# A change to a kernel

A Trainium2 kernel in raw Bass. Each change is traced through the code before it is run; then its result is given, and at the end why.

## The inputs

From the reference program:

~~~python
kernel_name = 'mk_xattn_seq_d1_seqx_r2_4e2fd5'
_drawn_inputs = setup_inputs
def setup_inputs(seed: int=0):
    np.random.seed(seed)
    _w = jnp.asarray
    def _rec_inputs():
        import jax
        import jax.numpy as jnp
        _rk = jax.random.key(seed)
        x = 7.22e-05 + 1 * jax.random.normal(jax.random.fold_in(_rk, 1), (32, 512, 512), jnp.float32)
        _lenS = 512 - jax.random.randint(jax.random.fold_in(_rk, 7), (32,), 0, max(1, 512 // 4) + 1, jnp.int32)
        _lenS2 = 512 - jax.random.randint(jax.random.fold_in(_rk, 8), (32,), 0, max(1, 512 // 4) + 1, jnp.int32)
        _ctx_1024P = jax.random.normal(jax.random.fold_in(_rk, 11), (32, 16, 512), jnp.float32)
        _ctx_1024c = jax.random.dirichlet(jax.random.fold_in(_rk, 511), 0.3 * jnp.ones((16,), jnp.float32), (32, 512))
        _ctx_1024t = jnp.einsum('bsk,bkd->bsd', _ctx_1024c, _ctx_1024P)
        _ctx_1024t = _ctx_1024t * jax.lax.rsqrt(jnp.mean(jnp.square(_ctx_1024t)) + 1e-12) * 0.953939
        ctx_1024 = 4.13588e-05 + 0.999923 * (_ctx_1024t + 0.3 * jax.random.normal(jax.random.fold_in(_rk, 611), (32, 512, 512), jnp.float32))
        return (x, ctx_1024)
    x, ctx_1024 = _rec_inputs()
    def _L0_xattn_setup():
        import jax, jax.numpy as jnp
        import numpy as np
        NH = 16
        key = jax.random.key(seed)
        ks = jax.random.split(key, 5)
        B, N, D = (4, 1024, 512)
        return {'tgt': jax.random.normal(ks[0], (B, N, D), dtype=jnp.float32), 'memory': jax.random.normal(ks[1], (B, N, D), dtype=jnp.float32), 'Wq': jax.random.normal(ks[2], (D, D), dtype=jnp.float32) * (1.0 / np.sqrt(D)), 'Wk': jax.random.normal(ks[3], (D, D), dtype=jnp.float32) * (1.0 / np.sqrt(D)), 'Wv': jax.random.normal(ks[4], (D, D), dtype=jnp.float32) * (1.0 / np.sqrt(D))}
    _L0_xattn_all = _L0_xattn_setup()
    _L0_xattn_in = {k: v for k, v in _L0_xattn_all.items() if k in ('Wq', 'Wk', 'Wv')}
    del _L0_xattn_all
    return {'x': x, 'ctx_1024': ctx_1024, 'L0_xattn_Wq': _L0_xattn_in['Wq'], 'L0_xattn_Wk': _L0_xattn_in['Wk'], 'L0_xattn_Wv': _L0_xattn_in['Wv']}
def setup_inputs(seed=0):
    import zlib
    import numpy as np
    out = dict(_drawn_inputs(seed))
    spreads = {}
    factors = {}
    for name, (base, spread) in spreads.items():
        noise = np.random.default_rng([zlib.crc32(name.encode()), seed]).standard_normal(out[name].shape)
        drawn = base * np.exp(spread * noise) if base else spread * noise
        out[name] = jnp.asarray(drawn.astype(out[name].dtype))
    for name, factor in factors.items():
        out[name] = (out[name] * factor).astype(out[name].dtype)
    return out
~~~

## The kernel

This version passes the check below. Lines that stand in the diff are not repeated here, as marked.

~~~python
from contextlib import ExitStack
import concourse.bass as bass
from concourse import mybir
F32 = mybir.dt.float32
F32R = mybir.dt.float32r
ALU = mybir.AluOpType
ACT = mybir.ActivationFunctionType
AX_X = mybir.AxisListType.X
P = 128
HEADS = 16
DK = 32
HPG = P // DK
BPG = 4
def cross_attention_add(nc, x, ctx, wq, wk, wv, out):
    B, N, D = x.shape
    T = N // P
    C = D // P
    HG = HEADS // HPG
# ... lines 19 to 28 stand in the diff
    HI, LO = 0, 1
    PASSES = ((HI, HI), (HI, LO), (LO, HI))
    DVE_GROUPS = (0, 2, 4, 6)
    POOL_GROUPS = (1, 3, 5, 7)
    assert T == 4 and C == 4 and HG == 4 and N == 512 and D == HEADS * DK
    x_rows = x.rearrange("b (j p) d -> p j b d", p=P)
    out_rows = out.rearrange("b (j p) d -> p j b d", p=P)
    with ExitStack() as stack:
        def sb(name, shape, dtype=F32, where=stack):
            return where.enter_context(nc.sbuf_tensor(name, shape, dtype))
# ... lines 39 to 65 stand in the diff
        row_sum = sb("row_sum", [P, HEADS])
        recip = sb("recip", [P, HEADS])
        bank = stack.enter_context(nc.psum_tensor("bank", [P, 8, 512], F32))
# ... lines 69 to 77 stand in the diff
        ident_ready, q_zeroed = sem("ident_ready"), sem("q_zeroed")
        bank_filled, dve_evacuated, act_evacuated = sem("bank_filled"), sem("dve_evacuated"), sem("act_evacuated")
        q_hi_ready, q_lo_ready = sem("q_hi_ready"), sem("q_lo_ready")
        scores_ready, max_ready, exp_ready = sem("scores_ready"), sem("max_ready"), sem("exp_ready")
        transposed, probs_t_ready = sem("transposed"), sem("probs_t_ready")
# ... lines 83 to 136 stand in the diff
            return slice(half * HALF, (half + 1) * HALF) if isinstance(j, int) and j == 0 else slice(0, D)
        def x_slot(j, g, cols=slice(0, D)):
# ... lines 139 to 159 stand in the diff
                sp.dma_start(out_rows[:, j, g * BPG:(g + 1) * BPG, cols], x_slot(j, g, cols)).then_inc(stored[g], 16)
            def reload(j, g):
# ... lines 162 to 191 stand in the diff
                    store(j, g)
                    if g - LAG >= 1:
                        reload(j, g - LAG)
                for g in range(G - LAG, G):
                    reload(j, g)
            with sp.Fori(2, T) as j:
                for g in range(G):
                    store(j, g)
            for g in range(G):
                sp.wait_ge(stored[g], (unit(T - 1) + 1) * 16)
        @block.gpsimd
        def _(pool):
            nc.gpsimd.memset(ident[:, :], 0.0).then_inc(ident_ready, 1)
            pool.wait_ge(ident_ready, 1)
            nc.gpsimd.affine_select(out=ident[:, :], in_=ident[:, :], compare_op=ALU.not_equal, fill=1.0, base=0,
                                    pattern=[[-1, P]], channel_multiplier=1).then_inc(ident_ready, 1)
            nc.gpsimd.memset(q_diag[:, :, :, :].bitcast(F32), 0.0).then_inc(q_zeroed, 1)
            def add_unit(j, half=1):
                cols = unit_cols(j, half)
                pool.wait_ge(att_ready, unit(j, half) + 1)
                for g in POOL_GROUPS:
                    pool.wait_ge(loaded[g], (j + 1) * 16)
                    xs = x_slot(j, g, cols)
                    a = att[:, cols]
                    nc.gpsimd.tensor_tensor(xs, xs, a.unsqueeze(1).to_broadcast([P, BPG, a.shape[1]]),
                                            ALU.add).then_inc(added[g], 1)
            add_unit(0, 0)
            add_unit(0, 1)
            with pool.Fori(1, T) as j:
                add_unit(j)
# ... lines 222 to 263 stand in the diff
                if h % HPG == 0:
                    pe.wait_ge(q_lo_ready, j * HG + g + 1)
                for a, b in PASSES:
                    last = mm(bank[:, h % S_BANKS, :], q_diag[:, a, h % Q_SLOTS, :], k_t[:, b, g, :],
                              start=((a, b) == PASSES[0]), stop=((a, b) == PASSES[-1]))
                last.then_inc(scores_ready, 1)
            def weigh_values(j, g):
                pe.wait_ge(probs_t_ready, j * HEADS + (g + 1) * HPG)
                if not (isinstance(j, int) and j == 0 and g == 0):
                    pe.wait_ge(att_t_ready, j * HG + g)
                for t in range(T):
                    for i in range(HPG):
                        h = g * HPG + i
                        last = mm(att_t_ps[i * DK:(i + 1) * DK, g, :], v[:, t, h * DK:(h + 1) * DK],
                                  probs_t[:, h % PT_SLOTS, t, :], start=(t == 0), stop=(t == T - 1),
                                  tile_position=(0, i * DK))
                last.then_inc(att_t_summed, 1)
            def turn_back(j, groups, half=1):
                pe.wait_ge(att_t_ready, j * HG + groups.stop)
                if not (isinstance(j, int) and unit(j, half) == 0):
                    pe.wait_ge(added[DVE_GROUPS[-1]], unit(j, half))
# ... lines 285 to 334 stand in the diff
                    last = nc.scalar.copy(q_diag[rows, HI, (g * HPG + i) % Q_SLOTS, :], q_t[rows, g, bass.ds(j * P, P)])
                last.then_inc(q_hi_ready, 1)
            def copy_transposed(j, h):
# ... lines 338 to 385 stand in the diff
                dve.wait_ge(scores_ready, j * HEADS + h + 1)
                nc.vector.tensor_reduce(neg_max[:, h:h + 1], bank[:, h % S_BANKS, :], AX_X, ALU.max,
                                        negate=True).then_inc(max_ready, 1)
            def invert_sums(j, g):
                dve.wait_ge(exp_ready, j * HEADS + (g + 1) * HPG)
                cols = slice(g * HPG, (g + 1) * HPG)
                nc.vector.reciprocal(recip[:, cols], row_sum[:, cols]).then_inc(recip_ready, 1)
            def copy_att_t(j, g):
                dve.wait_ge(att_t_summed, j * HG + g + 1)
                nc.vector.tensor_copy(att_t[:, g, :], att_t_ps[:, g, :]).then_inc(att_t_ready, 1)
            def normalize(j, half=1):
                cols = unit_cols(j, half)
                hs = slice(cols.start // DK, cols.stop // DK)
                dve.wait_ge(att_back, unit(j, half) + 1)
                dve.wait_ge(recip_ready, j * HG + hs.stop // HPG)
                if unit(j, half) > 0:
                    dve.wait_ge(added[POOL_GROUPS[-1]], unit(j, half))
                back = att_ps[:, cols].rearrange("p (h d) -> p h d", d=DK)
                inverse = recip[:, hs].unsqueeze(2).to_broadcast([P, hs.stop - hs.start, DK])
                nc.vector.tensor_tensor(att[:, cols].rearrange("p (h d) -> p h d", d=DK), back, inverse,
                                        ALU.mult).then_inc(att_ready, 1)
                nc.vector.tensor_tensor(back, back, inverse, ALU.mult).then_inc(att_ps_ready, 1)
            def add(j, g, half=1):
# ... lines 409 to 464 stand in the diff
def kernel(**inputs):
    import numpy as _np
    import concourse.bacc as _bacc
    from concourse import mybir as _mybir
    from concourse.bass_utils import run_bass_kernel_spmd as _run
    nc = _bacc.Bacc("TRN2", target_bir_lowering=False, num_devices=1)
    arrays, args = {}, []
    for name in _INS:
        a = _np.ascontiguousarray(inputs[name])
        arrays[f"in_{name}_dram"] = a
        args.append(nc.dram_tensor(f"in_{name}_dram", a.shape, _mybir.dt.from_np(a.dtype), kind="ExternalInput").ap())
    shape = arrays["in_x_dram"].shape
    out = nc.dram_tensor("out_0_dram", shape, _mybir.dt.float32, kind="ExternalOutput").ap()
    cross_attention_add(nc, *args, out)
    r = _run(nc, [arrays], core_ids=[0])
    return r.results[0]["out_0_dram"]
~~~

## The check

Each version is built for the chip and then run in the instruction-level simulator with its race detector on. The run must end, and the outputs must be finite and agree with the reference within bounds. A version can fail by a data race, a semaphore race, a deadlock, NaN or inf, wrong values, a read of memory that it has not written, or a refusal by the build. The simulator fills memory that was never written with NaN and refuses most reads of bytes that still belong to an earlier tile.

## Change 1, to the kernel above

~~~diff
--- before.py
+++ after.py
@@ -19,10 +19,11 @@
     G = B // BPG
     RING = G - 1
     HALF = D // 2
-    HALF_HEADS, HALF_GROUPS, HALF_TILES = HEADS // 2, HG // 2, HALF // P
+    HALF_HEADS, HALF_GROUPS = HEADS // 2, HG // 2
     AHEAD = 3
     MAX_AHEAD = 2
     S_BANKS = AHEAD + 1
+    FIRST_BACK = 2
     PT_SLOTS = HPG + 2
     Q_SLOTS = 2 * HPG
     SCALE = float(DK) ** -0.5
@@ -39,27 +40,24 @@
         def sem(name):
             return stack.enter_context(nc.semaphore(name))
         x_first = sb("x_first", [P, T, BPG, D])
-        RAW_KQ, RAW_V_WQ_T, WK_T, X0_T, WV_T, CTX_T = range(RING, RING + 6)
-        CTX_RAW = RING - 1
+        CTX_RAW, WV_RAW, X0_T, WK_T, W_T, CTX_T = RING - 3, RING - 2, RING - 1, RING + 1, RING + 3, RING + 5
         with ExitStack() as early:
-            sb("slots_before_wk_t", [P, WK_T, BPG, D], where=early)
-            wk_t = sb("wk_t", [P, 2, C, HALF], F32R, where=early)
-            sb("slots_before_wv_t", [P, WV_T - X0_T, BPG, D], where=early)
-            wv_t = sb("wv_t", [P, 2, C, HALF], F32R, where=early)
+            sb("x_slots", [P, X0_T, BPG, D], where=early)
+            x0_t = sb("x0_t", [P, 2, C, N], F32R, where=early)
+            wk_t = sb("wk_t", [P, 2, C, D], F32R, where=early)
+            w_t = sb("w_t", [P, 2, C, D], F32R, where=early)
             ctx_t = sb("ctx_t", [P, 2, C, N], F32R, where=early)
+            wq_raw = sb("wq_raw", [P, C, D], where=early)
+            wk_raw = sb("wk_raw", [P, C, D], where=early)
         ring = sb("ring", [P, 2 * RING, BPG, D])
-        ctx_raw = ring[:, CTX_RAW, :, :]
-        wk_raw, wq_raw = ring[:, RAW_KQ, 0:HALF_TILES, :], ring[:, RAW_KQ, HALF_TILES:, :]
-        wv_raw = ring[:, RAW_V_WQ_T, 0:HALF_TILES, :]
-        wq_t = ring[:, RAW_V_WQ_T, HALF_TILES:, :].rearrange("p a (c n) -> p (a c) n", n=HALF)
-        x0_t = ring[:, X0_T, :, :]
+        probs = sb("probs", [P, 2, N])
+        probs_t = sb("probs_t", [P, PT_SLOTS, T, P])
+        ctx_raw, wv_raw = ring[:, CTX_RAW, :, :], ring[:, WV_RAW, :, :]
         ident = sb("ident", [P, P])
         q_t = sb("q_t", [P, HG, N])
         q_diag = sb("q_diag", [P, 2, Q_SLOTS, P], F32R)
         k_t = sb("k_t", [P, 2, HG, N], F32R)
         v = sb("v", [P, T, D])
-        probs = sb("probs", [P, 2, N])
-        probs_t = sb("probs_t", [P, PT_SLOTS, T, P])
         att_t = sb("att_t", [P, HG, P])
         att = sb("att", [P, D])
         neg_max = sb("neg_max", [P, HEADS])
@@ -69,9 +67,10 @@
         PT_BANK, ATT_T_BANK, ATT_BANK = S_BANKS, S_BANKS + 2, S_BANKS + 3
         att_t_ps = bank[:, ATT_T_BANK, :].rearrange("p (g n) -> p g n", g=HG)
         att_ps = bank[:, ATT_BANK, :]
-        ctx_loaded, wk_loaded, x0_loaded, wq_loaded, wv_loaded = (
-            sem(n) for n in ("ctx_loaded", "wk_loaded", "x0_loaded", "wq_loaded", "wv_loaded"))
-        first_loaded = [sem(f"first_loaded{j}") for j in range(T)]
+        ctx_loaded, wk_loaded, x0_loaded, wv_loaded = (
+            sem(n) for n in ("ctx_loaded", "wk_loaded", "x0_loaded", "wv_loaded"))
+        wq_loaded = [sem("wq_left_loaded"), sem("wq_right_loaded")]
+        first_loaded, first_rest_loaded = sem("first_loaded"), sem("first_rest_loaded")
         loaded = [None] + [sem(f"loaded{g}") for g in range(1, G)]
         added = [sem(f"added{g}") for g in range(G)]
         stored = [sem(f"stored{g}") for g in range(G)]
@@ -83,54 +82,34 @@
         att_t_summed, att_t_ready = sem("att_t_summed"), sem("att_t_ready")
         att_back, recip_ready, att_ready, att_ps_ready = (
             sem("att_back"), sem("recip_ready"), sem("att_ready"), sem("att_ps_ready"))
-        STEPS = (
-            ["wq_t"] * HALF_TILES + ["x0_t"] * C + ["ctx_t"] * C + ["queries"] + ["wk_t"] * HALF_TILES
-            + ["queries", "lay out queries", "keys"] + ["wv_t"] * HALF_TILES + ["first scores", "keys"]
-            + ["values"] * (T // 2),
-            ["wq_t"] * HALF_TILES + ["wk_t"] * HALF_TILES + ["finish first half", "add", "queries", "add"]
-            + ["wv_t"] * HALF_TILES + ["queries", "lay out queries", "add", "keys", "first scores", "keys", "add"]
-            + ["values"] * (T // 2))
-        BANKS = ([0, 1] + [2, 3, 4, 5] + [6, 7, 0, 1] + [2] + [3, 4] + [5, 6] + [7, 4] + [5] + [6, 7],
-                 [0, 1] + [2, 3] + [4] + [5, 0] + [1, 3] + [4] + [5, 3])
-        EVACUATION = {"ctx_t": ["split"], "wk_t": ["split"], "wv_t": ["split"], "keys": ["split"], "x0_t": ["dve", "act"],
-                      "wq_t": ["dve", "act"], "queries": ["act"], "values": ["dve"]}
+        STEPS = (["wq_t", "wq_t", "wq_t", "wq_t", "x0_t", "x0_t", "x0_t", "x0_t"]
+                 + ["queries", "wk_t", "wk_t", "queries", "wk_t", "wk_t", "queries", "ctx_t", "ctx_t", "queries", "ctx_t", "ctx_t"]
+                 + ["keys", "wv_t", "wv_t", "keys", "wv_t", "wv_t", "keys", "lay out queries", "keys"]
+                 + ["values", "values", "first scores", "values", "values"])
+        VALUES_BANK = S_BANKS
+        EVACUATION = {"queries": "act", "values": "dve"}
         jobs, job_bank, steps, last_job = [], [], [], {}
-        for half in range(2):
-            banks, count = iter(BANKS[half]), {}
-            for what in STEPS[half]:
-                if what in EVACUATION:
-                    i = count[what] = count.get(what, -1) + 1
-                    steps.append((half, len(jobs)))
-                    jobs.append((what, i, half, EVACUATION[what][i % len(EVACUATION[what])]))
-                    job_bank.append(next(banks))
-                    last_job[what, half] = len(jobs)
-                else:
-                    steps.append((half, what))
-        last_job["ctx_t", 1], last_job["x0_t", 1] = last_job["ctx_t", 0], last_job["x0_t", 0]
-        NEEDS = {"keys": ("ctx_t", "wk_t"), "queries": ("x0_t", "wq_t"), "values": ("ctx_t", "wv_t")}
+        for what in STEPS:
+            if what in ("lay out queries", "first scores"):
+                steps.append(what)
+            else:
+                i = [kind for kind, *_ in jobs].count(what)
+                steps.append(len(jobs))
+                job_bank.append(VALUES_BANK + i if what == "values" else len(jobs) % 8)
+                jobs.append((what, i, EVACUATION.get(what, "split")))
+                last_job[what] = len(jobs)
+        NEEDS = {"queries": ("x0_t", "wq_t"), "keys": ("ctx_t", "wk_t"), "values": ("ctx_t", "wv_t")}
         by_act = [how in ("split", "act") for *_, how in jobs]
         by_dve = [how in ("split", "dve") for *_, how in jobs]
         def emptied(eng, n):
             eng.wait_ge(act_evacuated, sum(by_act[:n]))
             eng.wait_ge(dve_evacuated, sum(by_dve[:n]))
         def job_dest(n):
-            kind, i, half, _ = jobs[n]
-            ps = bank[:, job_bank[n], :]
-            two = ps.rearrange("p (a n) -> p a n", a=2)
-            if kind == "ctx_t":
-                return [ctx_t[:, part, i, :] for part in (HI, LO)], ps
-            if kind in ("wk_t", "wv_t"):
-                w = wk_t if kind == "wk_t" else wv_t
-                return [w[:, part, 2 * i:2 * i + 2, :] for part in (HI, LO)], two
-            if kind == "keys":
-                return [k_t[:, part, half * HALF_GROUPS + i, :] for part in (HI, LO)], ps
-            if kind == "x0_t":
-                return [x0_t[:, i, :]], ps
-            if kind == "wq_t":
-                return [wq_t[:, 2 * i:2 * i + 2, :]], two
-            if kind == "queries":
-                return [q_t[:, half * HALF_GROUPS + i, :]], ps
-            return [v[:, 2 * i:2 * i + 2, half * HALF:(half + 1) * HALF]], two
+            kind, i, how = jobs[n]
+            if how == "split":
+                to = {"wq_t": w_t, "x0_t": x0_t, "wk_t": wk_t, "ctx_t": ctx_t, "wv_t": w_t, "keys": k_t}[kind]
+                return to[:, HI, i, :], to[:, LO, i, :]
+            return q_t[:, i, :] if kind == "queries" else v[:, i, :]
         def unit(j, half=1):
             return j + half
         def unit_cols(j, half):
@@ -139,21 +118,13 @@
             if g == 0:
                 return x_first[:, j, :, cols]
             return ring[:, (j % 2) * RING + (g - 1), :, cols]
-        def laid_out_at(first, last_head, more):
-            return [h for h in range(HPG // 2, HEADS, HPG)
-                    if first <= h < last_head and (h + Q_SLOTS < HEADS and first == 0 and last_head == HEADS
-                                                   or h + Q_SLOTS >= HEADS and more)]
+        def laid_out_at(more):
+            return [h for h in range(HPG // 2, HEADS, HPG) if h + Q_SLOTS < HEADS or more]
         block = stack.enter_context(nc.Block())
         @block.sync
         def _(sp):
             def load(j, g):
-                if g == 0:
-                    sp.dma_start(x_first[:, j, 1:BPG, :], x_rows[:, j, 1:BPG, :]).then_inc(first_loaded[j], 16)
-                else:
-                    sp.dma_start(x_slot(j, g), x_rows[:, j, g * BPG:(g + 1) * BPG, :]).then_inc(loaded[g], 16)
-            def load_weights(half, w, to, loads):
-                rows = w[half * HALF:(half + 1) * HALF, :]
-                sp.dma_start(to, rows.rearrange("(t p) d -> p t d", p=P)).then_inc(loads, 16)
+                sp.dma_start(x_slot(j, g), x_rows[:, j, g * BPG:(g + 1) * BPG, :]).then_inc(loaded[g], 16)
             def store(j, g, half=1):
                 sp.wait_ge(added[g], unit(j, half) + 1)
                 cols = unit_cols(j, half)
@@ -162,30 +133,27 @@
                 sp.wait_ge(stored[g], (unit(j) + 1) * 16)
                 sp.wait_ge(loaded[g], (j + 2) * 16)
                 load(j + 2, g)
-            load_weights(0, wq, wq_raw, wq_loaded)
+            for cols, loads in zip((slice(0, HALF), slice(HALF, D)), wq_loaded):
+                sp.dma_start(wq_raw[:, :, cols], wq.rearrange("(t p) d -> p t d", p=P)[:, :, cols]).then_inc(loads, 16)
             sp.dma_start(x_first[:, :, 0, :], x_rows[:, :, 0, :]).then_inc(x0_loaded, 16)
-            sp.dma_start(ctx_raw, ctx[0].rearrange("(t p) d -> p t d", p=P)).then_inc(ctx_loaded, 16)
-            load_weights(0, wk, wk_raw, wk_loaded)
-            load_weights(0, wv, wv_raw, wv_loaded)
-            load(0, 0)
-            for g in range(1, G):
-                if g - 1 == CTX_RAW:
-                    sp.wait_ge(bank_filled, last_job["ctx_t", 0])
+            for rows, to, loads in ((wk, wk_raw, wk_loaded), (ctx[0], ctx_raw, ctx_loaded), (wv, wv_raw, wv_loaded)):
+                sp.dma_start(to[:, :, :], rows.rearrange("(t p) d -> p t d", p=P)).then_inc(loads, 16)
+            held_until = {CTX_RAW: last_job["ctx_t"], WV_RAW: last_job["wv_t"], X0_T: last_job["queries"],
+                          X0_T + 1: last_job["queries"], WK_T: last_job["keys"], WK_T + 1: last_job["keys"]}
+            sp.dma_start(x_first[:, 0, 1:BPG, :], x_rows[:, 0, 1:BPG, :]).then_inc(first_loaded, 16)
+            for g in range(1, CTX_RAW + 1):
                 load(0, g)
             for j in range(1, T):
-                load(j, 0)
-            sp.wait_ge(bank_filled, last_job["wv_t", 0])
-            load_weights(1, wq, wq_raw, wq_loaded)
-            load_weights(1, wk, wk_raw, wk_loaded)
-            load_weights(1, wv, wv_raw, wv_loaded)
-            for g in range(G):
-                store(0, g, 0)
-            held_until = {RAW_KQ: last_job["wk_t", 1], RAW_V_WQ_T: last_job["queries", 1], WK_T: last_job["keys", 1],
-                          X0_T: last_job["queries", 1]}
+                sp.dma_start(x_first[:, j, 1:BPG, :], x_rows[:, j, 1:BPG, :]).then_inc(first_rest_loaded, 16)
+            for g in range(CTX_RAW + 1, G):
+                sp.wait_ge(bank_filled, held_until[g - 1])
+                load(0, g)
             for g in range(1, G):
                 sp.wait_ge(bank_filled, held_until.get(RING + g - 1, len(jobs)))
                 sp.wait_ge(loaded[g], 16)
                 load(1, g)
+            for g in range(G):
+                store(0, g, 0)
             LAG = 2
             for j in range(2):
                 for g in range(G):
@@ -222,42 +190,30 @@
         @block.tensor
         def _(pe):
             mm = nc.tensor.matmul
-            inputs = {("ctx_t", 0): ctx_loaded, ("wk_t", 0): wk_loaded, ("x0_t", 0): x0_loaded, ("wq_t", 0): wq_loaded,
-                      ("wv_t", 0): wv_loaded}
-            used = {}
+            inputs = {("wq_t", 0): wq_loaded[0], ("wq_t", C // 2): wq_loaded[1], ("x0_t", 0): x0_loaded, ("wk_t", 0): wk_loaded,
+                      ("ctx_t", 0): ctx_loaded, ("wv_t", 0): wv_loaded}
+            raws = {"wq_t": wq_raw, "x0_t": x_first[:, :, 0, :], "wk_t": wk_raw, "ctx_t": ctx_raw, "wv_t": wv_raw}
             def project(n):
-                kind, i, half, _ = jobs[n]
+                kind, i, _ = jobs[n]
                 ps = bank[:, job_bank[n], :]
                 if (kind, i) in inputs:
-                    pe.wait_ge(inputs[kind, i], 16 * (half + 1))
-                before = max([used.get(job_bank[n], 0)] + [last_job[k, half] for k in NEEDS.get(kind, ())])
+                    pe.wait_ge(inputs[kind, i], 16)
+                users = [m + 1 for m in range(n) if job_bank[m] == job_bank[n]]
+                before = max(users[-1:] + [last_job[k] for k in NEEDS.get(kind, ())], default=0)
                 if before:
                     emptied(pe, before)
-                used[job_bank[n]] = n + 1
-                if kind in ("ctx_t", "x0_t"):
-                    raw = ctx_raw if kind == "ctx_t" else x_first[:, :, 0, :]
+                if kind in raws:
                     for t in range(T):
-                        last = nc.tensor.transpose(ps[:, t * P:(t + 1) * P], raw[:, t, i * P:(i + 1) * P], ident[:, :])
-                elif kind in ("wk_t", "wq_t", "wv_t"):
-                    raw = {"wk_t": wk_raw, "wq_t": wq_raw, "wv_t": wv_raw}[kind]
-                    for m in range(2 * HALF_TILES):
-                        c, t = 2 * i + m // HALF_TILES, m % HALF_TILES
-                        last = nc.tensor.transpose(ps[:, m * P:(m + 1) * P], raw[:, t, c * P:(c + 1) * P], ident[:, :])
-                elif kind == "keys":
+                        last = nc.tensor.transpose(ps[:, t * P:(t + 1) * P], raws[kind][:, t, i * P:(i + 1) * P], ident[:, :])
+                else:
+                    chunk = slice(i * P, (i + 1) * P)
                     for c in range(C):
                         for a, b in PASSES:
-                            last = mm(ps, wk_t[:, a, c, i * P:(i + 1) * P], ctx_t[:, b, c, :],
+                            left, right = {"queries": (w_t[:, a, c, chunk], x0_t[:, b, c, :]),
+                                           "keys": (wk_t[:, a, c, chunk], ctx_t[:, b, c, :]),
+                                           "values": (ctx_t[:, a, c, chunk], w_t[:, b, c, :])}[kind]
+                            last = mm(ps, left, right,
                                       start=(c == 0 and (a, b) == PASSES[0]), stop=(c == C - 1 and (a, b) == PASSES[-1]))
-                elif kind == "queries":
-                    for c in range(C):
-                        last = mm(ps, wq_t[:, c, i * P:(i + 1) * P], x0_t[:, c, :], start=(c == 0), stop=(c == C - 1))
-                else:
-                    for m in range(2):
-                        t = 2 * i + m
-                        for c in range(C):
-                            for a, b in PASSES:
-                                last = mm(ps[:, m * HALF:(m + 1) * HALF], ctx_t[:, a, c, t * P:(t + 1) * P], wv_t[:, b, c, :],
-                                          start=(c == 0 and (a, b) == PASSES[0]), stop=(c == C - 1 and (a, b) == PASSES[-1]))
                 last.then_inc(bank_filled, 1)
             def scores(j, h):
                 g = h // HPG
@@ -285,50 +241,48 @@
                 for g in groups:
                     last = nc.tensor.transpose(att_ps[:, g * P:(g + 1) * P], att_t[:, g, :], ident[:, :])
                 last.then_inc(att_back, 1)
-            def heads(j, first, last_head, more):
-                for h in range(first, last_head):
+            def heads(j, more):
+                for h in range(HEADS):
                     pe.wait_ge(exp_ready, j * HEADS + h + 1)
                     for t in range(T):
                         last = nc.tensor.transpose(bank[:, PT_BANK + h % 2, t * P:(t + 1) * P],
                                                    probs[:, h % 2, t * P:(t + 1) * P], ident[:, :])
                     last.then_inc(transposed, 1)
-                    if h + AHEAD < last_head:
+                    if h + AHEAD < HEADS:
                         scores(j, h + AHEAD)
                     elif more:
                         scores(j + 1, h + AHEAD - HEADS)
-                    if h % HPG == 1 and h - HPG >= first:
+                    if h % HPG == 1 and h > HPG:
                         weigh_values(j, h // HPG - 1)
-                weigh_values(j, last_head // HPG - 1)
+                    if isinstance(j, int) and j == 0 and h == HALF_HEADS + FIRST_BACK:
+                        turn_back(0, range(0, HALF_GROUPS), 0)
+                weigh_values(j, HG - 1)
             pe.wait_ge(ident_ready, 2)
-            for half, what in steps:
-                if what == "finish first half":
-                    turn_back(0, range(0, HALF_GROUPS), 0)
-                elif what == "first scores":
-                    emptied(pe, last_job["keys", half] - 1)
+            for what in steps:
+                if what == "first scores":
+                    emptied(pe, last_job["keys"])
                     for h in range(AHEAD):
-                        scores(0, half * HALF_HEADS + h)
+                        scores(0, h)
                 elif isinstance(what, int):
                     project(what)
-                    if what + 1 == last_job["values", half]:
-                        emptied(pe, what + 1)
-                        used.clear()
-                        heads(0, half * HALF_HEADS, (half + 1) * HALF_HEADS, half == 1)
-            turn_back(0, range(HALF_GROUPS, HG), 1)
+            emptied(pe, len(jobs))
+            heads(0, True)
+            turn_back(0, range(HALF_GROUPS, HG))
             with pe.Fori(1, T - 1) as j:
-                heads(j, 0, HEADS, True)
+                heads(j, True)
                 turn_back(j, range(HG))
-            heads(T - 1, 0, HEADS, False)
+            heads(T - 1, False)
             turn_back(T - 1, range(HG))
         @block.scalar
         def _(act):
             def empty(n):
                 if by_act[n]:
                     act.wait_ge(bank_filled, n + 1)
-                    to, ps = job_dest(n)
+                    ps = bank[:, job_bank[n], :]
                     if jobs[n][0] == "queries":
-                        nc.scalar.mul(to[0], ps, SCALE).then_inc(act_evacuated, 1)
+                        nc.scalar.mul(job_dest(n), ps, SCALE).then_inc(act_evacuated, 1)
                     else:
-                        nc.scalar.copy(to[HI], ps).then_inc(act_evacuated, 1)
+                        nc.scalar.copy(job_dest(n)[HI], ps).then_inc(act_evacuated, 1)
             def query_high(j, g):
                 for i in range(HPG):
                     rows = slice(i * DK, (i + 1) * DK)
@@ -338,48 +292,46 @@
                 act.wait_ge(transposed, j * HEADS + h + 1)
                 nc.scalar.copy(probs_t[:, h % PT_SLOTS, :, :],
                                bank[:, PT_BANK + h % 2, :].rearrange("p (t n) -> p t n", t=T)).then_inc(probs_t_ready, 1)
-            def heads(j, first, last_head, more):
-                for h in range(first, last_head):
+            def heads(j, more):
+                for h in range(HEADS):
                     act.wait_ge(max_ready, j * HEADS + h + 1)
                     nc.scalar.activation(probs[:, h % 2, :], bank[:, h % S_BANKS, :], ACT.Exp, bias=neg_max[:, h:h + 1],
                                          scale=1.0, accum_out=row_sum[:, h:h + 1]).then_inc(exp_ready, 1)
-                    if h > first:
+                    if h > 0:
                         copy_transposed(j, h - 1)
-                    if h in laid_out_at(first, last_head, more):
+                    if h in laid_out_at(more):
                         g = (h + Q_SLOTS) // HPG
                         act.wait_ge(scores_ready, j * HEADS + (g - 1) * HPG)
                         query_high(j + g // HG, g % HG)
-                copy_transposed(j, last_head - 1)
-            for half, what in steps:
+                copy_transposed(j, HEADS - 1)
+            for what in steps:
                 if what == "lay out queries":
-                    if half == 0:
-                        act.wait_ge(q_zeroed, 1)
-                    act.wait_ge(act_evacuated, sum(by_act[:last_job["queries", half]]))
-                    for g in range(half * HALF_GROUPS, (half + 1) * HALF_GROUPS):
+                    act.wait_ge(q_zeroed, 1)
+                    act.wait_ge(act_evacuated, sum(by_act[:last_job["queries"]]))
+                    for g in range(Q_SLOTS // HPG):
                         query_high(0, g)
                 elif isinstance(what, int):
                     empty(what)
-                    if what + 1 == last_job["values", half]:
-                        heads(0, half * HALF_HEADS, (half + 1) * HALF_HEADS, half == 1)
-            with act.Fori(1, T - 1) as j:
-                heads(j, 0, HEADS, True)
-            heads(T - 1, 0, HEADS, False)
+            with act.Fori(0, T - 1) as j:
+                heads(j, True)
+            heads(T - 1, False)
         @block.vector
         def _(dve):
             def empty(n):
                 if by_dve[n]:
-                    to, ps = job_dest(n)
-                    if jobs[n][3] == "split":
+                    ps = bank[:, job_bank[n], :]
+                    if jobs[n][-1] == "split":
+                        high, low = job_dest(n)
                         dve.wait_ge(act_evacuated, sum(by_act[:n + 1]))
-                        nc.vector.tensor_tensor(to[LO], ps, to[HI].bitcast(F32), ALU.subtract).then_inc(dve_evacuated, 1)
+                        nc.vector.tensor_tensor(low, ps, high.bitcast(F32), ALU.subtract).then_inc(dve_evacuated, 1)
                     else:
                         dve.wait_ge(bank_filled, n + 1)
-                        nc.vector.tensor_copy(to[0], ps).then_inc(dve_evacuated, 1)
+                        nc.vector.tensor_copy(job_dest(n), ps).then_inc(dve_evacuated, 1)
             def query_low(j, g):
                 dve.wait_ge(q_hi_ready, j * HG + g + 1)
                 for i in range(HPG):
                     rows, slot = slice(i * DK, (i + 1) * DK), (g * HPG + i) % Q_SLOTS
-                    last = nc.vector.tensor_tensor(q_diag[rows, LO, slot, :], q_t[rows, g, j * P:(j + 1) * P],
+                    last = nc.vector.tensor_tensor(q_diag[rows, LO, slot, :], q_t[rows, g, bass.ds(j * P, P)],
                                                    q_diag[rows, HI, slot, :].bitcast(F32), ALU.subtract)
                 last.then_inc(q_lo_ready, 1)
             def head_max(j, h):
@@ -409,56 +361,57 @@
                 cols = unit_cols(j, half)
                 dve.wait_ge(att_ps_ready, unit(j, half) + 1)
                 if g == 0:
-                    dve.wait_ge(first_loaded[j], 16)
+                    if isinstance(j, int) and j == 0:
+                        dve.wait_ge(first_loaded, 16)
+                    else:
+                        dve.wait_ge(first_rest_loaded, (T - 1) * 16)
                 else:
                     dve.wait_ge(loaded[g], (j + 1) * 16)
                 xs = x_slot(j, g, cols)
                 a = att_ps[:, cols]
                 nc.vector.tensor_tensor(xs, xs, a.unsqueeze(1).to_broadcast([P, BPG, a.shape[1]]),
                                         ALU.add).then_inc(added[g], 1)
-            def heads(j, first, last_head, more, adds):
+            def heads(j, more, adds):
                 adds = list(adds)
-                for h in range(first + MAX_AHEAD, last_head):
+                for h in range(MAX_AHEAD, HEADS):
                     head_max(j, h)
-                    if h % HPG == 2 and h - HPG >= first:
+                    if h % HPG == 2 and h > HPG:
                         invert_sums(j, h // HPG - 1)
-                    if h % HPG == 0 and h - 2 * HPG >= first:
+                    if h % HPG == 0 and h > HPG:
                         copy_att_t(j, h // HPG - 2)
-                    if h - AHEAD in laid_out_at(first, last_head, more):
+                    if h - AHEAD in laid_out_at(more):
                         g = (h - AHEAD + Q_SLOTS) // HPG
                         query_low(j + g // HG, g % HG)
                     if adds and h % 3 == 0:
                         add(*adds.pop(0))
+                    if isinstance(j, int) and j == 0 and h == HALF_HEADS + FIRST_BACK + AHEAD:
+                        normalize(0, 0)
+                        adds = [(0, g, 0) for g in DVE_GROUPS]
                 while adds:
                     add(*adds.pop(0))
-                g = last_head // HPG - 1
-                invert_sums(j, g)
-                copy_att_t(j, g - 1)
+                invert_sums(j, HG - 1)
+                copy_att_t(j, HG - 2)
                 if more:
                     for h in range(MAX_AHEAD):
                         head_max(j + 1, h)
                     query_low(j + 1, HALF_GROUPS - 1)
-                copy_att_t(j, g)
-            adds = [(0, g, 0) for g in DVE_GROUPS]
-            for half, what in steps:
-                if what == "finish first half":
-                    normalize(0, 0)
-                elif what == "add":
-                    add(*adds.pop(0))
-                elif what == "lay out queries":
-                    for g in range(half * HALF_GROUPS, (half + 1) * HALF_GROUPS):
+                copy_att_t(j, HG - 1)
+            for what in steps:
+                if what == "lay out queries":
+                    for g in range(Q_SLOTS // HPG):
                         query_low(0, g)
                 elif what == "first scores":
                     for h in range(MAX_AHEAD):
-                        head_max(0, half * HALF_HEADS + h)
-                elif isinstance(what, int):
+                        head_max(0, h)
+                else:
                     empty(what)
-                    if what + 1 == last_job["values", half]:
-                        heads(0, half * HALF_HEADS, (half + 1) * HALF_HEADS, half == 1, adds if half == 1 else [])
-            normalize(0, 1)
-            for j in range(1, T):
-                heads(j, 0, HEADS, j + 1 < T, [(j - 1, g) for g in DVE_GROUPS])
+            heads(0, True, [])
+            normalize(0)
+            with dve.Fori(1, T - 1) as j:
+                heads(j, True, [(j - 1, g) for g in DVE_GROUPS])
                 normalize(j)
+            heads(T - 1, False, [(T - 2, g) for g in DVE_GROUPS])
+            normalize(T - 1)
             for g in DVE_GROUPS:
                 add(T - 1, g)
 _INS = ["x", "ctx_1024", "L0_xattn_Wq", "L0_xattn_Wk", "L0_xattn_Wv"]
~~~

### Trace

**Step 1. Inventory, in diff order.**
- Constants: `HALF_TILES` goes, `FIRST_BACK = 2` arrives.
- Layout: the early tensors are `x0_t`, `wk_t`, `w_t`, `ctx_t`, `wq_raw`, `wk_raw`; `probs` and `probs_t` move to just behind `ring`.
- Semaphores: `first_loaded` becomes one semaphore plus `first_rest_loaded`; `wq_loaded` becomes a pair.
- Jobs: one list of whole-width jobs, banks `n % 8` or 4 to 7; `job_dest` is rewritten.
- SP: new load order and `held_until`; the half-0 stores follow the j=1 loads.
- PE: `project`, `heads`; `turn_back(0, ..., 0)` now sits inside head 10.
- ACT: `Fori(0, T - 1)`.
- DVE: `add` has new waits, `normalize(0, 0)` sits inside head 13, and the unrolled `for j in range(1, T)` becomes `dve.Fori(1, T - 1)` plus a tail.

**Step 2. Layout.** G=8, RING=7, and a slot is 8 KiB. CTX_RAW=4, WV_RAW=5, x0_t takes slots 6-7, wk_t 8-9, w_t 10-11, ctx_t 12-13, wq_raw 14, wk_raw 15. `ring` covers 0-13, and `probs` (4 KiB) with `probs_t` (12 KiB) lie exactly over 14-15. The final set of tensors is unchanged, so the total does not grow. Can `probs` overwrite a live `wk_raw`? The last wk_t job is n=13, and the first exponential waits on `max_ready`, which follows `scores_ready`, which PE signals after that job. Closed.

**Step 3. Job order and banks.** wq_t 0-3, x0_t 4-7, queries 8, 11, 14, 17, wk_t 9, 10, 12, 13, ctx_t 15, 16, 18, 19, keys 20, 23, 26, 27, wv_t 21, 22, 24, 25, values 28-31. So `last_job` is queries 18, ctx_t 20, wv_t 26, keys 28. Job 8 reuses bank 0 and calls `emptied(pe, 8)`, which covers job 0 and every wq_t and x0_t split. Is `w_t` overwritten by wv_t while queries still read it? ACT for job 21 does `act.wait_ge(bank_filled, n + 1)`, that is 22, beyond job 17. DVE follows ACT through `act_evacuated`. Ordered. The first scores use banks 0-2 after `emptied(pe, last_job["keys"])`, which covers jobs 24-27 in banks 0-3.

**Step 4. Arithmetic of the projections.** A transpose puts W[n, 128c+p] at `w_t[p, part, c, n]`. Queries multiply `w_t[:, a, c, chunk]` with `x0_t[:, b, c, :]` and give feature chunk by token. Values give token chunk by 512 features, one bank. Both match `q_t[:, i, :]` and `v[:, i, :]`. The left and right halves of wq, columns 0:256 and 256:512, are waited for at i=0 and i=2, the first jobs that read them.

**Step 5. Loads.** g=5, 6, 7 wait for 20, 26 and 18; slots 7 to 13 wait for 18, 28, 28, then 32. Each wait follows the PE's last read of the slot. `first_rest_loaded` takes three DMAs on one semaphore; the wait is for 48, the full count, so no partial mix can meet it.

**Step 6. Trip j=0, is there a deadlock around head 10?** PE at h=10 issues `scores(0, 13)`, then `turn_back(0, range(0, 2), 0)` waits `att_t_ready` 2. DVE supplies that at h=12 with `copy_att_t(0, 1)`, after `head_max(0, 12)`, whose scores PE issued at h=9. DVE at h=13 needs score 13, issued before the turn back. `normalize(0, 0)` needs `att_back` 1 and `recip_ready` 2 (inverted at h=6 and h=10). Then `adds = [(0, g, 0) for g in DVE_GROUPS]`; one runs at h=15 and the `while` drains the others. The later `turn_back(0, range(2, 4))` waits `added[6]` at 1, which those adds reach. No cycle.

**Step 7. DVE query layout.** `query_low` uses `bass.ds(j * P, P)`, so it accepts a loop register. Groups run 2, 3 at h=5, 9, then (j+1, 0) at h=13 and (j+1, 1) after the loop. ACT produces `q_hi_ready` in the same order.

**Step 8. DVE loop, first trip.** The adds passed in are `[(j - 1, g) for g in DVE_GROUPS]`, with `j` now the Fori value instead of a Python integer. What does `add(j - 1, g)` select when that value is 0? `unit_cols` returns the half only `if isinstance(j, int) and j == 0 else slice(0, D)`. `j - 1` is a register expression, so the test is false and `cols` is 0:512. Unrolled, the same call was `add(0, g)` and took 256:512.

So on trip j=1 DVE writes `x_first[:, 0, :, 0:512]` and, for g=2, 4, 6, all 512 columns of ring slots 1, 3, 5. Columns 0:256 had already received the attention in `add(0, g, 0)`. Bank 7 still holds the normalized first half, since `turn_back(0, range(2, 4))` writes only 256:512 and `normalize(0)`, with integer 0, scales only 256:512. The second add would therefore leave x + 2·att in those columns.

**Step 9. Is that second write ordered against the store?** SP runs `store(0, g, 0)`: it waits `added[g]` at 1 and starts a DMA that reads `x_slot(0, g)` columns 0:256. DVE's second add waits `att_ps_ready` 2 and either `first_rest_loaded` 48 or `loaded[g]` 16. Every one of those loads was issued before the half-0 stores, and nothing DVE, PE, ACT or Pool waits for at this point comes from `stored`. The DMA read and the DVE write of the same bytes have no order. The Trainium skill's DMA page puts a transfer's completion at its semaphore's full count, and no wait on it stands here. An early store gives correct values; a late one gives doubled attention.

**Step 10. Remaining places.** Trip j=2 adds unit 1 at full width, which is right; the tail uses integers. Pool's Fori starts at 1, so its full width is right. In `normalize`, `if unit(j, half) > 0` now tests a register expression; the printed lines do not show how the builder treats its truth value. If it is taken as true, the wait is the right one; a refusal there is possible but unsupported.

**Step 11. Weighing.** The unordered overlap between the half-0 store and DVE's full-width add for unit 1 exists on every schedule, and the race detector should meet it before values are compared. Wrong values are the second candidate, a refusal over the register comparison the third. The forecast is a data race in SBUF.

Verdict before the run: it fails with a data race (chance of passing: 6 in 100).

### Result

The version failed with a data race.

~~~text
RaceCondition: Single-core race (core 0)
WRITE(x_first) without proper synchronization with prior op READ(x_first) that updates stored0 to 16, but this WRITE only waited on stored0 >= 0. The prior op is SDMA packets on HWDGE queue of SP (qSPDynamicHW) engines 0,1,2,3,4,5,6,7,8,9,10,11,12,13,14,15 (#24 on engine 0).
Prior Instruction I-94 :  SP DMACopy wait:S[added0]>=1 out=[dt.float32@out_0_dram_set:[[512, 128], [262144, 4], [1, 256]]] in=[dt.float32@x_first_set:[[8192, 128], [512, 4], [1, 256]]] queue=qSPDynamicHW mode=Copy oob_is_err=True cce_op=AluOpType.bypass single_packet=False ant_dge_precooked=True  update:S[stored0]+=16
Current Instruction I-1913 : DVE TensorTensor out=[dt.float32@x_first_set:R[DVE_tmp_1920][[8192, 128], [1, 2048]]] in=[dt.float32@x_first_set:R[DVE_tmp_1920][[8192, 128], [1, 2048]], dt.float32@bank_set+3584:[[4096, 128], [0, 4], [1, 512]]] op=AluOpType.add  update:S[added0]++1
~~~

## Trying a fix

Steps 8 and 9 found it: I-1913 is DVE's add of group 0 at register `j - 1`, 2048 wide; I-94 is the half-0 store, still reading 256 columns, `stored0` unawaited. Unit 1 needs an integer 0, so the first trip must be peeled; other loops pass correct widths.

~~~diff
--- before.py
+++ after.py
@@ -408,5 +408,7 @@
             heads(0, True, [])
             normalize(0)
-            with dve.Fori(1, T - 1) as j:
+            heads(1, True, [(0, g) for g in DVE_GROUPS])
+            normalize(1)
+            with dve.Fori(2, T - 1) as j:
                 heads(j, True, [(j - 1, g) for g in DVE_GROUPS])
                 normalize(j)
~~~

With integer 0, `unit_cols` gives 256:512, disjoint from the half-0 store, and no column receives the attention twice. `add(0, 0)` waits `first_loaded`, which fits its slot, and semaphore counts stay the same. `dve.Fori(2, T - 1)` keeps one trip. The risks left are that single-trip loop and a second race that the first one hid; the traced waits make these small. Chance of passing: 86 in 100.

The patched version passed the check.

The run confirms the cure: the doubled range is gone as well as the race, with no wait added. It was not run on a chip. "must be peeled" is too strong; the unrolled `for j in range(1, T)` of the version before the change would also serve. What it gives up is small: DVE's `Fori` now holds one trip, and trip j=1 is written out.

## Why change 1 failed

The deciding rule is the DMA page's: a transfer is known to be finished only once its full semaphore count has arrived. Before the change, `for j in range(1, T)` kept `j - 1` an integer, so the adds for unit 1 took 256:512, disjoint from what the half-0 stores read, and needed no wait on `stored`.

A chip would be exposed too. Nothing orders the DMA read against the write, and a late store would send out x plus twice the attention (not run).

The trace in hindsight. The forecast was right, and by the real cause. Step 8 decided it by asking what `isinstance(j, int)` gives for a register; step 9 found no wait on `stored`.

Two slips, both harmless. Step 2 asks "Can `probs` overwrite a live `wk_raw`?", but `probs` is 4 KiB and covers only the first half of slot 14, `wq_raw`; slot 15 lies under the last 8 KiB of `probs_t`. Its last reader, job 13, still precedes those writes. Step 10 says that trip j=2 "adds unit 1", but that trip calls `add(1, g)`, whose `unit(1)` is 2; unit 1 is the add of trip j=1 that races, as step 11 names it. The full width that step 10 gives for trip j=2 is right.

Step 10 left open the truth value of `unit(j, half) > 0`; the build went through, so it was not refused.

To carry over. When an unrolled Python loop becomes a `Fori`, re-evaluate every `isinstance(j, int)` or `j == 0` special case reached with that index or one derived from it, such as `j - 1`. The first trip can silently take the general branch and touch bytes that an outstanding DMA still reads.
